# A change to a kernel

A Trainium2 kernel in Tile for eight cores. Each change is traced through the code before it is run; then its result is given, and at the end why.

## The inputs

From the reference program:

~~~python
kernel_name = 'mk_seq_preln_d1_jaxref_r8_ee496f'
~~~

The reference program's inputs, by name, type and shape, before any split over the cores:

~~~text
L0_attn_x: bfloat16 [1, 2048, 256]
L0_attn_Wq: bfloat16 [256, 256]
L0_attn_bq: bfloat16 [256]
L0_attn_Wk: bfloat16 [256, 64]
L0_attn_bk: bfloat16 [64]
L0_attn_Wv: bfloat16 [256, 64]
L0_attn_bv: bfloat16 [64]
L0_attn_Wo: bfloat16 [256, 256]
L0_attn_bo: bfloat16 [256]
L0_ffn_gate_w: bfloat16 [64, 256]
L0_ffn_experts_w1: bfloat16 [64, 176, 256]
L0_ffn_experts_w2: bfloat16 [64, 256, 176]
L0_ffn_shared_gate_up: bfloat16 [704, 256]
L0_ffn_shared_down: bfloat16 [256, 352]
~~~

## The kernel

This version passes the check below.

~~~python
import numpy as np
import ml_dtypes
import concourse.bass as bass
import concourse.tile as tile
from concourse import mybir
F32 = mybir.dt.float32
BF = mybir.dt.bfloat16
I32 = mybir.dt.int32
ACT = mybir.ActivationFunctionType
ALU = mybir.AluOpType
AX = mybir.AxisListType
NEG = -1.0e30
EPS = 1e-5
SHIFT = 60.0
SH = ("core_a", "core_b", "hbm")
def input_shard_spec():
    return {
        "L0_ffn_experts_w1": (SH, None, None),
        "L0_ffn_experts_w2": (SH, None, None),
    }
def _tables():
    freqs = 10000.0 ** (-(np.arange(0, 256, 2, dtype=np.float32) / np.float32(256)))
    freqs = freqs[:8].astype(np.float32)
    tab = np.zeros((8, 128, 514), np.float32)
    msk = np.zeros((8, 128, 384), np.float32)
    p = np.arange(128)
    d = p % 32
    isk = d >= 16
    m = (d % 16) // 2
    r = p % 32
    sgn = np.where(d % 2 == 0, -1.0, 1.0)
    for c in range(8):
        t = (8 * np.arange(256) + c).astype(np.float32)
        ang = (t[None, :] * freqs[m][:, None]).astype(np.float32)
        tab[c, :, 0:256] = np.where(isk[:, None], np.cos(ang), 1.0)
        tab[c, :, 256:512] = np.where(isk[:, None], np.sin(ang) * sgn[:, None], 0.0)
        tab[c, :, 512] = isk
        tab[c, :, 513] = d == 0
        ck = np.repeat(np.arange(8), 32)
        ik = np.tile(np.arange(32), 8)
        msk[c, :, 0:256] = np.where(
            (8 * ik + ck)[None, :] > (8 * r + c)[:, None], NEG, 0.0)
        ck = np.repeat(np.arange(8), 16)
        ik = np.tile(np.arange(16), 8)
        msk[c, :, 256:384] = np.where(
            ((8 * ik + ck)[None, :] > (8 * r + c)[:, None]) & (r < 16)[:, None], NEG, 0.0)
    fix = np.zeros((128, 128 + 128 + 64), np.float32)
    fix[:, 0:128] = np.eye(128)
    fix[:, 128:256] = (r[:, None] == (np.arange(128) % 32)[None, :])
    fix[:, 256:320] = (r[:, None] == (np.arange(64) % 16)[None, :])
    return tab, msk.astype(ml_dtypes.bfloat16), fix.astype(ml_dtypes.bfloat16)
SWAP = [i ^ 1 for i in range(32)]
SUMS = [16 + (i % 16) for i in range(32)]
CH = [128, 128, 96]
PIECES = [(0, 2), (2, 4), (4, 8), (8, 11)]
def kernel(tc, ins, outs):
    nc = tc.nc
    V, S, G, T, Y = nc.vector, nc.scalar, nc.gpsimd, nc.tensor, nc.sync
    x_in = ins["L0_attn_x"]
    out = outs[0]
    tab_np, msk_np, fix_np = _tables()
    tab_d = nc.inline_tensor(tab_np.reshape(1024, 514), name="tabs")
    msk_d = nc.inline_tensor(msk_np.reshape(1024, 384), name="masks")
    fix_d = nc.inline_tensor(fix_np, name="fixed")
    with tc.sbuf_pool(name="const", bufs=1) as cp, \
            tc.sbuf_pool(name="work", bufs=2) as wp, \
            tc.psum_pool(name="psS", bufs=2) as psS, \
            tc.psum_pool(name="psP", bufs=2) as psP, \
            tc.psum_pool(name="psY", bufs=1) as psY, \
            tc.psum_pool(name="psV", bufs=1) as psV:
        def big(dtype=F32, shape=(128, 2, 512)):
            return psS.tile(list(shape), dtype, name="S", tag="S")
        def ph_(dtype=F32, shape=(128, 512)):
            return psP.tile(list(shape), dtype, name="P", tag="P")
        def one(dtype=F32, shape=(128, 512)):
            return psP.tile(list(shape), dtype, name="M", tag="P")
        y0 = psY.tile([128, 256], F32, name="y0")
        pid = Y.partition_id()
        xt = cp.tile([128, 2, 256], BF, name="xt")
        xv = x_in[0].rearrange("(a p c) h -> p a c h", a=2, p=128, c=8)
        Y.dma_start(out=xt[:].unsqueeze(2), in_=xv[:, :, bass.ds(pid, 1), :])
        wk0 = cp.tile([128, 2, 64], BF, name="wk0")
        wv0 = cp.tile([128, 2, 64], BF, name="wv0")
        wq0 = cp.tile([128, 2, 256], BF, name="wq0")
        fix = cp.tile([128, 320], BF, name="fix")
        S.dma_start(out=fix[:], in_=fix_d[:, :])
        S.dma_start(out=wk0[:], in_=ins["L0_attn_Wk"].rearrange("(k p) n -> p k n", p=128))
        S.dma_start(out=wv0[:], in_=ins["L0_attn_Wv"].rearrange("(k p) n -> p k n", p=128))
        S.dma_start(out=wq0[:], in_=ins["L0_attn_Wq"].rearrange("(k p) n -> p k n", p=128))
        tab = cp.tile([128, 514], F32, name="tab")
        Y.dma_start(out=tab[:], in_=tab_d[bass.ds(pid * 128, 128), :])
        msk = cp.tile([128, 384], BF, name="msk")
        Y.dma_start(out=msk[:], in_=msk_d[bass.ds(pid * 128, 128), :])
        w1r = cp.tile([128, 11, 256], BF, name="w1r", tag="R1")
        w1v = ins["L0_ffn_experts_w1"].rearrange("e i h -> (e i) h").rearrange("(p u) h -> p u h", u=11)
        Y.dma_start(out=w1r[:], in_=w1v)
        w2r = cp.tile([128, 2, 8, 176], BF, name="w2r", tag="R2")
        w2v = ins["L0_ffn_experts_w2"].rearrange("e (k p) i -> p k e i", p=128)
        for k in range(2):
            Y.dma_start(out=w2r[:, k], in_=w2v[:, k])
        wo = cp.tile([128, 4, 256], BF, name="wo")
        gwr = cp.tile([64, 256], BF, name="gwr")
        sur = cp.tile([128, 6, 256], BF, name="sur")
        sdr = cp.tile([128, 2, 352], BF, name="sdr")
        gu = ins["L0_ffn_shared_gate_up"]
        ident = fix[:, 0:128]
        oh1 = fix[:, 128:256]
        oh2 = fix[:, 256:320]
        V.memset(y0[:], 0.0)
        wrm = cp.tile([128, 512], BF, name="wrm")
        V.memset(wrm[:], 0.0)
        wkv = cp.tile([128, 2, 4, 32], BF, name="wkv")
        wq = cp.tile([128, 2, 4, 4, 32], BF, name="wq")
        V.memset(wq[:], 0.0)
        bkv = cp.tile([1, 4, 32], BF, name="bkv")
        bq = cp.tile([1, 4, 4, 32], BF, name="bq")
        V.memset(bq[:], 0.0)
        ones = cp.tile([1, 256], BF, name="ones")
        V.memset(ones[:], 1.0)
        cst = cp.tile([128, 4], F32, name="cst")
        V.memset(cst[:, 0:1], 0.0)
        V.memset(cst[:, 1:2], -SHIFT)
        V.memset(cst[:, 2:4], -0.5)
        S.dma_start(out=bkv[:, :, 16:32], in_=ins["L0_attn_bk"].rearrange("(g d) -> g d", g=4).unsqueeze(0))
        S.dma_start(out=bkv[:, :, 0:16], in_=ins["L0_attn_bv"].rearrange("(g d) -> g d", g=4).unsqueeze(0))
        bqs = cp.tile([1, 256], BF, name="bqs")
        S.dma_start(out=bqs[:], in_=ins["L0_attn_bq"][:].unsqueeze(0))
        G.tensor_copy(out=bq[:, :, :, 16:32], in_=bqs[:].rearrange("o (g h d) -> o h g d", g=4, h=4))
        S.preload_act_table_set("exp_and_others")
        G.memset(wo[:], 0.0)
        V.tensor_copy(out=wkv[:, :, :, 0:16], in_=wv0[:].rearrange("p k (g d) -> p k g d", g=4))
        V.tensor_copy(out=wkv[:, :, :, 16:32], in_=wk0[:].rearrange("p k (g d) -> p k g d", g=4))
        for k in range(2):
            V.tensor_copy(out=wq[:, k, :, :, 16:32], in_=wq0[:, k, :].rearrange("p (g h d) -> p h g d", g=4, h=4))
        def warm(n):
            mw = big()[:, 0]
            for i in range(n):
                T.matmul(mw, lhsT=wrm[:, 0:128], rhs=wrm[:], start=True, stop=True)
        warm(14)
        for g in range(4):
            Y.dma_start(out=wo[32 * g:32 * g + 16, :, :],
                        in_=ins["L0_attn_Wo"][64 * g:64 * g + 64, :].rearrange("(h d) n -> d h n", d=16))
        Y.dma_start(out=wo[16:32, 0, :], in_=ins["L0_attn_bo"][:].unsqueeze(0).broadcast_to([16, 256]))
        Y.dma_start(out=gwr[:], in_=ins["L0_ffn_gate_w"][:, :])
        for half in range(2):
            base = 352 * half
            Y.dma_start(out=sur[:, 3 * half:3 * half + 2, :],
                        in_=gu[base:base + 256, :].rearrange("(k p) h -> p k h", p=128))
            Y.dma_start(out=sur[0:96, 3 * half + 2, :], in_=gu[base + 256:base + 352, :])
        Y.dma_start(out=sdr[:], in_=ins["L0_ffn_shared_down"].rearrange("(k p) i -> p k i", p=128))
        esel = cp.tile([64, 64, 16], BF, name="esel")
        G.tensor_copy(out=esel[:], in_=ident[0:64, 0:64].unsqueeze(2).broadcast_to([64, 64, 16]))
        def layernorm(srcs, dsts, tag):
            n = len(srcs)
            st = wp.tile([128, n, 6], F32, name="lnst", tag=f"lnst{tag}")
            mv = wp.tile([128, n, 2], F32, name="lnmv", tag=f"lnmv{tag}")
            rs = wp.tile([128, 2, n], F32, name="lnrs", tag=f"lnrs{tag}")
            for i in range(n):
                V.bn_stats(out=st[:, i], in_=srcs[i])
            for i in range(n):
                V.bn_aggr(out=mv[:, i], in_=st[:, i])
            V.tensor_scalar_add(out=rs[:, 0], in0=mv[:, :, 1], scalar1=EPS)
            G.tensor_tensor(out=rs[:, 1], in0=rs[:, 0], in1=cst[:, 2:2 + n], op=ALU.pow)
            for i in range(n):
                V.tensor_scalar(out=dsts[i], in0=srcs[i], scalar1=mv[:, i, 0:1], scalar2=rs[:, 1, i:i + 1],
                                op0=ALU.subtract, op1=ALU.mult)
        groups = [list(range(8))]
        kvm = cp.tile([128, 256], BF, name="kvm")
        kva = cp.tile([128, 8, 256], BF, name="kva")
        wpk = cp.tile([128, 11, 512], BF, name="wpk")
        wall = [cp.tile([128, 8, 512 * (e - s)], BF, name=f"wall{s}") for s, e in PIECES]
        ym = [cp.tile([128, 256], BF, name=f"ym{a}") for a in range(2)]
        ya = [cp.tile([128, 8, 256], BF, name=f"ya{a}") for a in range(2)]
        NP = len(PIECES)
        with tc.collective(replica_groups=groups,
                           shared_outs=[kva[:]] + [w[:] for w in wall] + [y[:] for y in ya],
                           sems=3 + NP) as cc:
            xn = cp.tile([128, 2, 256], BF, name="xn", tag="XN")
            xT = cp.tile([128, 2, 256], BF, name="xT")
            layernorm([xt[:, 0, :], xt[:, 1, :]], [xn[:, 0, :], xn[:, 1, :]], "0")
            pt = one(BF, (128, 2, 2, 128))
            for a in range(2):
                for k in range(2):
                    T.transpose(pt[:, k, a, :], xn[:, a, 128 * k:128 * k + 128], ident)
            V.tensor_copy(out=xT[:], in_=pt[:].rearrange("p k a t -> p k (a t)"))
            cosT, sinT = tab[:, 0:256], tab[:, 256:512]
            pkv = one(F32, (128, 256))[:]
            for k in range(2):
                T.matmul(pkv, lhsT=wkv[:, k].rearrange("p g d -> p (g d)"), rhs=xT[:, k, :],
                         start=(k == 0), stop=False)
            T.matmul(pkv, lhsT=bkv[:].rearrange("p g d -> p (g d)"), rhs=ones[:], start=False, stop=True)
            t0 = wp.tile([128, 256], F32, name="t0", bufs=1)
            t1 = wp.tile([128, 256], F32, name="t1", bufs=1)
            V.stream_shuffle(out=t1[:], in_=pkv, mask=SWAP)
            V.tensor_tensor(out=t0[:], in0=pkv, in1=cosT, op=ALU.mult)
            V.tensor_tensor(out=t1[:], in0=t1[:], in1=sinT, op=ALU.mult)
            V.tensor_tensor(out=kvm[:], in0=t0[:], in1=t1[:], op=ALU.add)
            cc.remote_dma_broadcast_einops(kva[:], kvm[:], remote_sem=cc.sems[0],
                                           repeat="R p f -> S p R f")
            cc.wait_inc(cc.sems[0], 16, acquire=[kva[:]])
            q1 = cp.tile([128, 8, 4, 32], BF, name="q1")
            q2 = cp.tile([128, 8, 4, 32], BF, name="q2")
            q0a = wp.tile([128, 4, 128], F32, name="q0a", bufs=1)
            q0b = wp.tile([128, 4, 128], F32, name="q0b", bufs=1)
            def qproj(a):
                pq = ph_()[:]
                sl = slice(128 * a, 128 * a + 128)
                pq3 = pq.rearrange("p (h t) -> p h t", h=4)
                for h in range(4):
                    for k in range(2):
                        T.matmul(pq3[:, h, :], lhsT=wq[:, k, h].rearrange("p g d -> p (g d)"),
                                 rhs=xT[:, k, sl], start=(k == 0), stop=False)
                    T.matmul(pq3[:, h, :], lhsT=bq[:, h].rearrange("p g d -> p (g d)"),
                             rhs=ones[:, 0:128], start=False, stop=True)
                cosb = cosT[:, sl].unsqueeze(1).broadcast_to([128, 4, 128])
                sinb = sinT[:, sl].unsqueeze(1).broadcast_to([128, 4, 128])
                V.stream_shuffle(out=q0b[:].rearrange("p h t -> p (h t)"), in_=pq, mask=SWAP)
                V.tensor_tensor(out=q0a[:], in0=pq3, in1=cosb, op=ALU.mult)
                V.tensor_tensor(out=q0b[:], in0=q0b[:], in1=sinb, op=ALU.mult)
                V.tensor_tensor(out=q1[:, 4 * a:4 * a + 4].rearrange("p b h i -> p h b i"),
                                in0=q0a[:].rearrange("p h (b i) -> p h b i", b=4),
                                in1=q0b[:].rearrange("p h (b i) -> p h b i", b=4), op=ALU.add)
            qproj(0)
            def wtrans(u0):
                n = min(2, 11 - u0)
                o = ph_(BF, (128, 2, 512))
                for i in range(n):
                    u = u0 + i
                    for k in range(2):
                        T.transpose(o[:, i, 128 * k:128 * k + 128], w1r[:, u, 128 * k:128 * k + 128], ident)
                    for k in range(2):
                        T.transpose(o[:, i, 256 + 128 * k:384 + 128 * k],
                                    w2r[:, k].rearrange("p e (r u) -> p (e r) u", u=11)[:, :, u], ident)
                S.copy(wpk[:, u0:u0 + n, :], o[:, 0:n, :])
            for i, (us, ue) in enumerate(PIECES):
                for u in range(us, ue, 2):
                    wtrans(u)
                cc.remote_dma_broadcast_einops(wall[i][:], wpk[:, us:ue, :].rearrange("p u f -> p (u f)"),
                                               remote_sem=cc.sems[1 + i], repeat="R p f -> S p R f")
                cc.wait_inc(cc.sems[1 + i], 16, acquire=[wall[i][:]])
            kau = cp.tile([128, 16, 8, 16], BF, name="kau", tag="R1")
            vau = cp.tile([128, 16, 4, 32], BF, name="vau", tag="R2")
            vre = cp.tile([128, 16, 8, 16], BF, name="vre")
            mpad = cp.tile([128, 8, 4, 32], BF, name="mpad")
            G.memset(mpad[:], 0.0)
            kv5 = kva[:].rearrange("p c (j i) -> p j c i", i=16)
            def p1_step(b, g):
                r = slice(32 * g, 32 * g + 32)
                if b == 0:
                    ck, ni, cs = 8, 32, 1
                else:
                    ck, ni, cs = 2, 32 * b + 32, 4
                mb = one()
                o = mb[:, 0:ck * ni].rearrange("p (c i) -> p c i", c=ck)
                T.matmul(o, lhsT=q1[r, b].rearrange("p h i -> p (h i)"),
                         rhs=kva[r, ::cs, 0:ni], start=True, stop=False)
                T.matmul(o[:, :, ni - 32:ni], lhsT=oh1[r, :],
                         rhs=msk[r, 0:256].rearrange("p (c i) -> p c i", c=8)[:, ::cs],
                         start=False, stop=True)
                V.tensor_reduce(out=mpad[:, b, g, 0:1], in_=mb[:, 0:ck * ni], axis=AX.X, op=ALU.max, negate=True)
            def p1_fin(b):
                mt = one(BF, (128, 128))
                T.transpose(mt[:], mpad[:, b].rearrange("p g d -> p (g d)"), ident)
                V.tensor_tensor(out=q2[:, b], in0=mt[:].rearrange("p (h i) -> p h i", h=4),
                                in1=q1[:, b], op=ALU.add)
            def p1_steps(b):
                return [lambda g=g: p1_step(b, g) for g in range(4)] + [lambda: p1_fin(b)]
            on = cp.tile([128, 4, 256], BF, name="on")
            sr = cp.tile([128, 2, 4, 128], F32, name="sr")
            pvs = {}
            def qk(b, js, gp, bias):
                nj = 2 * b + 2
                s2 = big()
                pb = wp.tile([128, 2, 512], BF, name="pb", tag="pb", bufs=6)
                n = 0
                for jj, j in enumerate(js):
                    lh = j == nj - 1
                    w = 64 if lh else 128
                    for gg in range(2):
                        r = slice(64 * gp + 32 * gg, 64 * gp + 32 * gg + 32)
                        qs = q2[r, b, :, 16:32] if lh else q2[r, b]
                        T.matmul(s2[:, gg, 128 * jj:128 * jj + w].rearrange("p (h i) -> p h i", h=4),
                                 lhsT=kau[r, j].rearrange("p c i -> p (c i)"), rhs=qs,
                                 start=True, stop=(j < nj - 2))
                    if j >= nj - 2:
                        for gg in range(2):
                            r = slice(64 * gp + 32 * gg, 64 * gp + 32 * gg + 32)
                            o = s2[:, gg, 128 * jj:128 * jj + w]
                            o = o if lh else o.rearrange("p (h i) -> p h i", h=4)[:, :, 0:16]
                            rh = oh2[r, :] if lh else oh2[r, :].rearrange("p (h i) -> p h i", h=4)
                            T.matmul(o, lhsT=msk[r, 256:384], rhs=rh, start=False, stop=True)
                    n += w
                S.activation(pb[:, :, 0:n], s2[:, :, 0:n], ACT.Exp, bias=bias)
                return pb
            def pvmm(b, js, pbs):
                nj = 2 * b + 2
                if js[0] == 0:
                    pvs[b] = psV.tile([128, 256], F32, name="pv", tag="pv")
                    V.memset(pvs[b][:, 0:128], 0.0)
                pv = pvs[b][:, 0:128]
                for jj, j in enumerate(js):
                    lh = j == nj - 1
                    w = 64 if lh else 128
                    for g in range(4):
                        o = pv[32 * g:32 * g + 32, :]
                        o = o.rearrange("p (h i) -> p h i", h=4)[:, :, 16:32] if lh else o
                        rh = pbs[g // 2][:, g % 2, 128 * jj:128 * jj + w]
                        rh = rh.rearrange("p (h i) -> p h i", h=4) if lh else rh
                        T.matmul(o, lhsT=vau[:, j, g, :], rhs=rh, start=False, stop=lh,
                                 skip_group_check=True)
                if js[-1] == nj - 1:
                    bb = b % 4
                    pc = wp.tile([128, 128], F32, name="pvc")
                    V.tensor_copy(out=pc[:], in_=pv)
                    V.stream_shuffle(out=sr[:, 0, bb], in_=pc[:], mask=SUMS)
                    V.reciprocal(out=sr[:, 1, bb], in_=sr[:, 0, bb])
                    V.tensor_tensor(out=on[:, :, 32 * b:32 * b + 32], in0=pc[:].rearrange("p (h i) -> p h i", h=4),
                                    in1=sr[:, 1, bb].rearrange("p (h i) -> p h i", h=4), op=ALU.mult)
            x2 = cp.tile([128, 2, 256], F32, name="x2")
            xn2 = cp.tile([128, 2, 256], BF, name="xn2", tag="XN")
            xT2 = cp.tile([128, 2, 256], BF, name="xT2")
            cbs = cp.tile([128, 8, 256], BF, name="cbs")
            suT = cp.tile([128, 2, 704], BF, name="suT")
            sdT = cp.tile([128, 3, 256], BF, name="sdT")
            gT = cp.tile([128, 2, 64], BF, name="gT")
            def post(a, scale):
                sl = slice(128 * a, 128 * a + 128)
                pa = one(F32, (128, 256))[:]
                for h in range(4):
                    T.matmul(pa, lhsT=on[:, h, sl], rhs=wo[:, h, :], start=(h == 0), stop=(h == 3))
                V.tensor_tensor(out=x2[:, a, :], in0=pa, in1=xt[:, a, :], op=ALU.add)
                layernorm([x2[:, a, :]], [xn2[:, a, :]], f"p{a}")
                p2 = one(BF, (128, 2, 128))[:]
                for k in range(2):
                    T.transpose(p2[:, k, :], xn2[:, a, 128 * k:128 * k + 128], ident)
                V.tensor_copy(out=xT2[:, :, sl], in_=p2)
                pl = one(F32, (128, 64))[:]
                for k in range(2):
                    T.matmul(pl, lhsT=xT2[:, k, sl], rhs=gT[:, k, :], start=(k == 0), stop=(k == 1))
                lg = wp.tile([128, 64], F32, name="lg")
                V.tensor_copy(out=lg[:], in_=pl)
                t8 = wp.tile([128, 8], F32, name="t8")
                V.max(out=t8[:], in_=lg[:])
                nm = wp.tile([128, 1], F32, name="nm")
                V.tensor_scalar_mul(out=nm[:], in0=t8[:, 0:1], scalar1=-1.0)
                ex = wp.tile([128, 64], F32, name="ex")
                S.activation(ex[:], lg[:], ACT.Exp, bias=nm[:])
                cu = wp.tile([128, 64], F32, name="cu")
                sm = wp.tile([128, 2], F32, name="sm")
                V.scalar_tensor_tensor(out=cu[:], in0=lg[:], scalar=t8[:, 5:6], in1=ex[:],
                                       op0=ALU.is_ge, op1=ALU.mult, accum_out=sm[:, 0:1])
                V.reciprocal(out=sm[:, 1:2], in_=sm[:, 0:1])
                cb = wp.tile([128, 64], BF, name="cb")
                V.tensor_scalar(out=cb[:], in0=cu[:], scalar1=sm[:, 1:2], scalar2=scale, op0=ALU.mult, op1=ALU.mult)
                pc_ = one(BF, (128, 128))
                T.transpose(pc_[0:64, :], cb[:], ident)
                cT = wp.tile([64, 128], BF, name="cT")
                V.tensor_copy(out=cT[:], in_=pc_[0:64, :])
                for hf in range(2):
                    pc = one(F32, (128, 4, 128))
                    for g in range(4):
                        e0 = 8 * (4 * hf + g)
                        T.matmul(pc[:, g, :], lhsT=esel[:, e0:e0 + 8, :].rearrange("p e r -> p (e r)"), rhs=cT[:],
                                 start=True, stop=True)
                    V.tensor_copy(out=cbs[:, 4 * hf:4 * hf + 4, sl], in_=pc[:])
            def wsl(g, u):
                i = [k for k, (s, e) in enumerate(PIECES) if s <= u < e][0]
                o = 512 * (u - PIECES[i][0])
                return wall[i][:, g, o:o + 512]
            yps = [y0[:], None]
            started = [True, False]
            def down(a, lhs, rhs, last=False):
                T.matmul(yps[a], lhsT=lhs, rhs=rhs, start=not started[a], stop=last, skip_group_check=True)
                started[a] = True
            def shared_up(a):
                sl = slice(128 * a, 128 * a + 128)
                hs = wp.tile([128, 3, 128], BF, name="hss", bufs=1)
                pg = [ph_()[:], ph_()[:]]
                for half in range(2):
                    for q in range(3):
                        n = CH[q]
                        o = 352 * half + 128 * q
                        for k in range(2):
                            T.matmul(pg[half][0:n, 128 * q:128 * q + 128], lhsT=suT[:, k, o:o + n],
                                     rhs=xT2[:, k, sl], start=(k == 0), stop=(k == 1))
                for (p, c0, c1) in ((128, 0, 256), (96, 256, 384)):
                    sg = wp.tile([128, 384], F32, name="sg", bufs=1)
                    h3 = hs[:].rearrange("p q t -> p (q t)")
                    if a == 0:
                        S.activation(sg[0:p, c0:c1], pg[0][0:p, c0:c1], ACT.Tanh, scale=0.5)
                        V.scalar_tensor_tensor(out=sg[0:p, c0:c1], in0=sg[0:p, c0:c1], scalar=1.0,
                                               in1=pg[0][0:p, c0:c1], op0=ALU.add, op1=ALU.mult)
                        V.tensor_tensor(out=h3[0:p, c0:c1], in0=sg[0:p, c0:c1], in1=pg[1][0:p, c0:c1], op=ALU.mult)
                    else:
                        S.activation(sg[0:p, c0:c1], pg[0][0:p, c0:c1], ACT.Silu)
                        V.scalar_tensor_tensor(out=h3[0:p, c0:c1], in0=sg[0:p, c0:c1], scalar=2.0,
                                               in1=pg[1][0:p, c0:c1], op0=ALU.mult, op1=ALU.mult)
                def fin():
                    for q in range(3):
                        n = CH[q]
                        down(a, hs[0:n, q, :], sdT[0:n, q, :])
                return fin
            def ffn_up(a, u, g0, ng, ph):
                sl = slice(128 * a, 128 * a + 128)
                ph3 = ph.rearrange("p (g t) -> p g t", g=ng)
                for i in range(ng):
                    w = wsl(g0 + i, u)
                    for k in range(2):
                        T.matmul(ph3[:, i, :], lhsT=w[:, 128 * k:128 * k + 128], rhs=xT2[:, k, sl],
                                 start=(k == 0), stop=(k == 1))
                if ng == 8:
                    hc = wp.tile([128, ng, 128], BF, name="hc8", tag="pb", bufs=6)
                    hd = wp.tile([128, ng, 128], BF, name="hd8", tag="pb", bufs=6)
                else:
                    hc = wp.tile([128, ng, 128], BF, name="hc", bufs=3)
                    hd = wp.tile([128, ng, 128], BF, name="hd", bufs=2)
                if a == 0:
                    hb = wp.tile([128, ng, 128], F32, name="hb", bufs=2)
                    S.activation(hb[:, 0:ng], ph3, ACT.Tanh, scale=0.5)
                    V.scalar_tensor_tensor(out=hd[:, 0:ng], in0=hb[:, 0:ng], scalar=1.0, in1=ph3,
                                           op0=ALU.add, op1=ALU.mult)
                else:
                    S.activation(hd[:, 0:ng], ph3, ACT.Silu)
                V.tensor_tensor(out=hc[:, 0:ng], in0=hd[:, 0:ng], in1=cbs[:, g0:g0 + ng, sl], op=ALU.mult)
                def fin(last=False):
                    for i in range(ng):
                        down(a, hc[:, i, :], wsl(g0 + i, u)[:, 256:512], last and i == ng - 1)
                return fin
            p1_order = [3, 2, 1, 0, 7, 6, 5, 4]
            for f in p1_steps(3):
                f()
            V.tensor_scalar(out=kau[:, 0:8], in0=kv5[:, 0:8], scalar1=tab[:, 512:513], scalar2=tab[:, 513:514],
                            op0=ALU.mult, op1=ALU.add)
            G.tensor_copy(out=vre[:, 0:8], in_=kv5[:, 0:8])
            G.memset(vau[:], 1.0)
            def vtrans(h):
                pv_ = ph_(BF, (128, 8, 128))[:]
                for j in range(8):
                    T.transpose(pv_[:, j, :], vre[:, 8 * h + j].rearrange("p c i -> p (c i)"), ident)
                V.tensor_copy(out=vau[:, 8 * h:8 * h + 8, :, 0:16],
                              in_=pv_.rearrange("p j (g d) -> p j g d", g=4)[:, :, :, 0:16])
            vtrans(0)
            side = []
            side += p1_steps(2) + p1_steps(1) + p1_steps(0)
            side.append(lambda: qproj(1))
            def late_keys():
                V.tensor_scalar(out=kau[:, 8:16], in0=kv5[:, 8:16], scalar1=tab[:, 512:513],
                                scalar2=tab[:, 513:514], op0=ALU.mult, op1=ALU.add)
                G.tensor_copy(out=vre[:, 8:16], in_=kv5[:, 8:16])
                vtrans(1)
            side.append(late_keys)
            def shared_prep1():
                for k in range(2):
                    o_ = ph_(BF, (128, 1024))
                    for q in range(6):
                        n = CH[q % 3]
                        o = 352 * (q // 3) + 128 * (q % 3)
                        T.transpose(o_[:, o:o + n], sur[0:n, q, 128 * k:128 * k + 128], ident[0:n, 0:n])
                    V.tensor_copy(out=suT[:, k, :], in_=o_[:, 0:704])
            def shared_prep2():
                o_ = ph_(BF, (128, 1024))
                for q in range(3):
                    n = CH[q]
                    for k in range(2):
                        T.transpose(o_[0:n, 256 * q + 128 * k:256 * q + 128 * k + 128],
                                    sdr[:, k, 128 * q:128 * q + n], ident)
                for k in range(2):
                    T.transpose(o_[:, 768 + 64 * k:832 + 64 * k], gwr[:, 128 * k:128 * k + 128], ident[0:64, 0:64])
                V.tensor_scalar_mul(out=sdT[:, 0:2, :], in0=o_[:, 0:512].rearrange("p (q n) -> p q n", q=2),
                                    scalar1=0.5)
                V.tensor_scalar_mul(out=sdT[0:96, 2, :], in0=o_[0:96, 512:768], scalar1=0.5)
                V.tensor_copy(out=gT[:], in_=o_[:, 768:896].rearrange("p (k n) -> p k n", k=2))
                V.tensor_scalar_mul(out=wo[:], in0=wo[:], scalar1=1.0 / 16.0)
            side += p1_steps(7)
            side += [shared_prep1, shared_prep2]
            side += p1_steps(6)
            def pairs(bs):
                return [(b, list(range(j0, min(j0 + 4, 2 * b + 2)))) for b in bs for j0 in range(0, 2 * b + 2, 4)]
            work0, work1 = pairs((3, 2, 1, 0)), pairs((7, 6, 5, 4))
            work = work0 + work1
            side += p1_steps(5) + p1_steps(4)
            need = {2: 5, 1: 10, 0: 15, 7: 22, 6: 29, 5: 34, 4: 39}
            ffn0 = [(u, 4 * h) for u in range(11) for h in range(2)]
            pend = []
            def ffn0_step():
                if ffn0:
                    u, g0 = ffn0.pop(0)
                    pend.append(ffn_up(0, u, g0, 4, ph_()[:]))
                if len(pend) > 2:
                    pend.pop(0)()
            st = {"done": 0}
            def advance(upto):
                while st["done"] < min(upto, len(side)):
                    side[st["done"]]()
                    st["done"] += 1
            hist = []
            hold = 4
            for i, (b, js) in enumerate(work):
                if js[0] == 0 and b in need:
                    advance(need[b])
                pbs = [qk(b, js, 0, cst[:, 1:2])]
                advance(st["done"] + 2)
                if i > len(work0) + 2 and len(ffn0) > hold:
                    ffn0_step()
                pbs.append(qk(b, js, 1, cst[:, 1:2]))
                advance(st["done"] + 2)
                hist.append((b, js, pbs))
                if len(hist) > 1:
                    pvmm(*hist.pop(0))
                if i == len(work0) + 1:
                    post(0, 0.5)
                    pend.append(shared_up(0))
                if i > len(work0) + 2 and len(ffn0) > hold:
                    ffn0_step()
            while hist:
                pvmm(*hist.pop(0))
            post(1, 1.0)
            while ffn0 or pend:
                ffn0_step() if ffn0 else pend.pop(0)()
            yps[1] = psV.tile([128, 256], F32, name="y1", tag="pv")[:]
            ov = out[0].rearrange("(a p c) h -> p a c h", a=2, p=128, c=8)
            def send(a):
                V.tensor_tensor(out=ym[a][:], in0=yps[a], in1=x2[:, a, :], op=ALU.add)
                cc.remote_dma_broadcast_einops(ya[a][:], ym[a][:], remote_sem=cc.sems[1 + NP + a],
                                               repeat="R p f -> S p R f")
                cc.wait_inc(cc.sems[1 + NP + a], 16, acquire=[ya[a][:]])
                Y.dma_start(out=ov[:, a], in_=ya[a][:])
            send(0)
            pend.append(shared_up(1))
            for u in range(11):
                if u % 3 == 2:
                    for g0 in (0, 4):
                        pend.append(ffn_up(1, u, g0, 4, ph_()[:]))
                else:
                    pend.append(ffn_up(1, u, 0, 8, big()[:].rearrange("p a b -> p (a b)")))
                while len(pend) > 2:
                    pend.pop(0)()
            while pend:
                f = pend.pop(0)
                f(True) if not pend else f()
            send(1)
~~~

## The check

Each version is built for the chip and then run in the instruction-level simulator with its race detector on. The run must end, and the outputs must be finite and agree with the reference within bounds. A version can fail by a data race, a semaphore race, a deadlock, NaN or inf, wrong values, a read of memory that it has not written, or a refusal by the build. The simulator fills memory that was never written with NaN and refuses most reads of bytes that still belong to an earlier tile. Tile gives a tile its slot at its first write; tiles of one tag take their slots in the order in which the code first writes them, while other ready work may be reordered; a deadlock over slots is found when the kernel is built.

## Change 1, to the kernel above

~~~diff
--- before.py
+++ after.py
@@ -106,7 +106,6 @@
         ident = fix[:, 0:128]
         oh1 = fix[:, 128:256]
         oh2 = fix[:, 256:320]
-        V.memset(y0[:], 0.0)
         wrm = cp.tile([128, 512], BF, name="wrm")
         V.memset(wrm[:], 0.0)
         wkv = cp.tile([128, 2, 4, 32], BF, name="wkv")
@@ -221,9 +220,10 @@
                                 in0=q0a[:].rearrange("p h (b i) -> p h b i", b=4),
                                 in1=q0b[:].rearrange("p h (b i) -> p h b i", b=4), op=ALU.add)
             qproj(0)
+            qproj(1)
             def wtrans(u0):
                 n = min(2, 11 - u0)
-                o = ph_(BF, (128, 2, 512))
+                o = big(BF, (128, 4, 512))
                 for i in range(n):
                     u = u0 + i
                     for k in range(2):
@@ -238,35 +238,35 @@
                 cc.remote_dma_broadcast_einops(wall[i][:], wpk[:, us:ue, :].rearrange("p u f -> p (u f)"),
                                                remote_sem=cc.sems[1 + i], repeat="R p f -> S p R f")
                 cc.wait_inc(cc.sems[1 + i], 16, acquire=[wall[i][:]])
-            kau = cp.tile([128, 16, 8, 16], BF, name="kau", tag="R1")
+            kau = cp.tile([128, 16, 8, 16], BF, name="kau")
             vau = cp.tile([128, 16, 4, 32], BF, name="vau", tag="R2")
-            vre = cp.tile([128, 16, 8, 16], BF, name="vre")
+            vre = cp.tile([128, 16, 8, 16], BF, name="vre", tag="R3")
             mpad = cp.tile([128, 8, 4, 32], BF, name="mpad")
             G.memset(mpad[:], 0.0)
             kv5 = kva[:].rearrange("p c (j i) -> p j c i", i=16)
-            def p1_step(b, g):
-                r = slice(32 * g, 32 * g + 32)
-                if b == 0:
-                    ck, ni, cs = 8, 32, 1
-                else:
-                    ck, ni, cs = 2, 32 * b + 32, 4
-                mb = one()
-                o = mb[:, 0:ck * ni].rearrange("p (c i) -> p c i", c=ck)
-                T.matmul(o, lhsT=q1[r, b].rearrange("p h i -> p (h i)"),
-                         rhs=kva[r, ::cs, 0:ni], start=True, stop=False)
-                T.matmul(o[:, :, ni - 32:ni], lhsT=oh1[r, :],
-                         rhs=msk[r, 0:256].rearrange("p (c i) -> p c i", c=8)[:, ::cs],
-                         start=False, stop=True)
-                V.tensor_reduce(out=mpad[:, b, g, 0:1], in_=mb[:, 0:ck * ni], axis=AX.X, op=ALU.max, negate=True)
+            def p1_step(b, g0, ng):
+                ck, ni, cs = (8, 32, 1) if b == 0 else (2, 32 * b + 32, 4)
+                mb = one(F32, (128, ng, 512 // ng))
+                for gg in range(ng):
+                    r = slice(32 * (g0 + gg), 32 * (g0 + gg) + 32)
+                    o = mb[:, gg, 0:ck * ni].rearrange("p (c i) -> p c i", c=ck)
+                    T.matmul(o, lhsT=q1[r, b].rearrange("p h i -> p (h i)"),
+                             rhs=kva[r, ::cs, 0:ni], start=True, stop=False)
+                    T.matmul(o[:, :, ni - 32:ni], lhsT=oh1[r, :],
+                             rhs=msk[r, 0:256].rearrange("p (c i) -> p c i", c=8)[:, ::cs],
+                             start=False, stop=True)
+                V.tensor_reduce(out=mpad[:, b, g0:g0 + ng, 0], in_=mb[:, :, 0:ck * ni], axis=AX.X, op=ALU.max,
+                                negate=True)
             def p1_fin(b):
                 mt = one(BF, (128, 128))
                 T.transpose(mt[:], mpad[:, b].rearrange("p g d -> p (g d)"), ident)
                 V.tensor_tensor(out=q2[:, b], in0=mt[:].rearrange("p (h i) -> p h i", h=4),
                                 in1=q1[:, b], op=ALU.add)
             def p1_steps(b):
-                return [lambda g=g: p1_step(b, g) for g in range(4)] + [lambda: p1_fin(b)]
+                ng = 2 if b < 4 else 1
+                return [lambda g=g: p1_step(b, g, ng) for g in range(0, 4, ng)] + [lambda: p1_fin(b)]
             on = cp.tile([128, 4, 256], BF, name="on")
-            sr = cp.tile([128, 2, 4, 128], F32, name="sr")
+            sr = cp.tile([128, 2, 4, 128], F32, name="sr", tag="R3")
             pvs = {}
             def qk(b, js, gp, bias):
                 nj = 2 * b + 2
@@ -296,7 +296,6 @@
                 nj = 2 * b + 2
                 if js[0] == 0:
                     pvs[b] = psV.tile([128, 256], F32, name="pv", tag="pv")
-                    V.memset(pvs[b][:, 0:128], 0.0)
                 pv = pvs[b][:, 0:128]
                 for jj, j in enumerate(js):
                     lh = j == nj - 1
@@ -306,7 +305,7 @@
                         o = o.rearrange("p (h i) -> p h i", h=4)[:, :, 16:32] if lh else o
                         rh = pbs[g // 2][:, g % 2, 128 * jj:128 * jj + w]
                         rh = rh.rearrange("p (h i) -> p h i", h=4) if lh else rh
-                        T.matmul(o, lhsT=vau[:, j, g, :], rhs=rh, start=False, stop=lh,
+                        T.matmul(o, lhsT=vau[:, j, g, :], rhs=rh, start=(j == 0), stop=lh,
                                  skip_group_check=True)
                 if js[-1] == nj - 1:
                     bb = b % 4
@@ -314,7 +313,7 @@
                     V.tensor_copy(out=pc[:], in_=pv)
                     V.stream_shuffle(out=sr[:, 0, bb], in_=pc[:], mask=SUMS)
                     V.reciprocal(out=sr[:, 1, bb], in_=sr[:, 0, bb])
-                    V.tensor_tensor(out=on[:, :, 32 * b:32 * b + 32], in0=pc[:].rearrange("p (h i) -> p h i", h=4),
+                    G.tensor_tensor(out=on[:, :, 32 * b:32 * b + 32], in0=pc[:].rearrange("p (h i) -> p h i", h=4),
                                     in1=sr[:, 1, bb].rearrange("p (h i) -> p h i", h=4), op=ALU.mult)
             x2 = cp.tile([128, 2, 256], F32, name="x2")
             xn2 = cp.tile([128, 2, 256], BF, name="xn2", tag="XN")
@@ -368,7 +367,7 @@
                 o = 512 * (u - PIECES[i][0])
                 return wall[i][:, g, o:o + 512]
             yps = [y0[:], None]
-            started = [True, False]
+            started = [False, False]
             def down(a, lhs, rhs, last=False):
                 T.matmul(yps[a], lhsT=lhs, rhs=rhs, start=not started[a], stop=last, skip_group_check=True)
                 started[a] = True
@@ -440,15 +439,14 @@
                 V.tensor_copy(out=vau[:, 8 * h:8 * h + 8, :, 0:16],
                               in_=pv_.rearrange("p j (g d) -> p j g d", g=4)[:, :, :, 0:16])
             vtrans(0)
+            for f in p1_steps(2):
+                f()
             side = []
-            side += p1_steps(2) + p1_steps(1) + p1_steps(0)
-            side.append(lambda: qproj(1))
-            def late_keys():
-                V.tensor_scalar(out=kau[:, 8:16], in0=kv5[:, 8:16], scalar1=tab[:, 512:513],
-                                scalar2=tab[:, 513:514], op0=ALU.mult, op1=ALU.add)
-                G.tensor_copy(out=vre[:, 8:16], in_=kv5[:, 8:16])
-                vtrans(1)
-            side.append(late_keys)
+            side += p1_steps(1) + p1_steps(0)
+            V.tensor_scalar(out=kau[:, 8:16], in0=kv5[:, 8:16], scalar1=tab[:, 512:513],
+                            scalar2=tab[:, 513:514], op0=ALU.mult, op1=ALU.add)
+            G.tensor_copy(out=vre[:, 8:16], in_=kv5[:, 8:16])
+            vtrans(1)
             def shared_prep1():
                 for k in range(2):
                     o_ = ph_(BF, (128, 1024))
@@ -456,7 +454,7 @@
                         n = CH[q % 3]
                         o = 352 * (q // 3) + 128 * (q % 3)
                         T.transpose(o_[:, o:o + n], sur[0:n, q, 128 * k:128 * k + 128], ident[0:n, 0:n])
-                    V.tensor_copy(out=suT[:, k, :], in_=o_[:, 0:704])
+                    S.copy(suT[:, k, :], o_[:, 0:704])
             def shared_prep2():
                 o_ = ph_(BF, (128, 1024))
                 for q in range(3):
@@ -471,15 +469,13 @@
                 V.tensor_scalar_mul(out=sdT[0:96, 2, :], in0=o_[0:96, 512:768], scalar1=0.5)
                 V.tensor_copy(out=gT[:], in_=o_[:, 768:896].rearrange("p (k n) -> p k n", k=2))
                 V.tensor_scalar_mul(out=wo[:], in0=wo[:], scalar1=1.0 / 16.0)
-            side += p1_steps(7)
-            side += [shared_prep1, shared_prep2]
-            side += p1_steps(6)
+            for bb in (7, 6, 5, 4):
+                side += p1_steps(bb)
             def pairs(bs):
                 return [(b, list(range(j0, min(j0 + 4, 2 * b + 2)))) for b in bs for j0 in range(0, 2 * b + 2, 4)]
             work0, work1 = pairs((3, 2, 1, 0)), pairs((7, 6, 5, 4))
             work = work0 + work1
-            side += p1_steps(5) + p1_steps(4)
-            need = {2: 5, 1: 10, 0: 15, 7: 22, 6: 29, 5: 34, 4: 39}
+            need = {1: 3, 0: 6, 7: 11, 6: 16, 5: 21, 4: 26}
             ffn0 = [(u, 4 * h) for u in range(11) for h in range(2)]
             pend = []
             def ffn0_step():
@@ -494,7 +490,7 @@
                     side[st["done"]]()
                     st["done"] += 1
             hist = []
-            hold = 4
+            hold = 6
             for i, (b, js) in enumerate(work):
                 if js[0] == 0 and b in need:
                     advance(need[b])
@@ -507,6 +503,9 @@
                 hist.append((b, js, pbs))
                 if len(hist) > 1:
                     pvmm(*hist.pop(0))
+                if i == 2:
+                    shared_prep1()
+                    shared_prep2()
                 if i == len(work0) + 1:
                     post(0, 0.5)
                     pend.append(shared_up(0))
~~~

### Trace

1. Hunks in the diff's order.
   - The `y0` memset goes; `started` becomes `[False, False]`.
   - `qproj(1)` moves up beside `qproj(0)`.
   - `wtrans` takes its PSUM tile from tag `S` instead of `P`.
   - `kau` leaves tag `R1`; `vre` and `sr` now share tag `R3`.
   - `p1_step(b, g0, ng)` puts `ng` heads' scores in one PSUM bank, with `ng = 2` for `b < 4`.
   - The `pv` memset goes, and `start=(j == 0)` replaces `start=False`.
   - The `on` product moves to GpSimd.
   - `p1_steps(2)` and the late keys run before the loop; `side` and `need` are recounted.
   - `suT` is copied by ScalarE; the shared preparation runs at `i == 2`; `hold` is 6.

2. `y0` without its memset. Is every element overwritten first? The first entry of `pend` is `shared_up(0)`, whose `fin` starts with `q = 0`, `n = 128`: `down(0, hs[0:128, 0, :], sdT[0:128, 0, :])`. Its output is all 128 partitions by 256 columns, with `start=True`. Later calls have `start=False` and add. `y0` is the only tile of `psY`, so no other group clears those bits. This closes on `started[a] = True`.

3. `qproj(1)` early. It reads `xT`, `wq`, `bq`, `ones` and `tab`, all written above it. It reuses `q0a` and `q0b`, whose reuse Tile orders from the access history, and fills `q1[:, 4:8]`, first read by `p1_step` for `b >= 4`. No missing writer.

4. `wtrans` in `big(BF, (128, 4, 512))`. Size: 4*512*2 = 4096 bytes, equal to the default 2*512*4. PSUM totals 4 banks for `S`, 2 for `P`, 1 for `y0` and 1 for `pv`, which is 8. Only `i` = 0 and 1 are written (bytes 0 to 2047, one bank), and `o[:, 0:n, :]` reads exactly those. For the last unit, `u0 = 10`, `n = 1`. Fine.

5. Slots and space. `kau` adds 16*8*16*2 = 4096 bytes of its own, while `sr` (2*4*128*4 = 4096) folds into `vre`'s 4096, so the sum is unchanged. Could `sr` wait for ever on `vre`? The accesses of `vre` are the two `G.tensor_copy` calls and the transposes of `vtrans(0)` and `vtrans(1)`, all now issued before the work loop. `sr` is first written by `V.stream_shuffle(out=sr[:, 0, bb], ...)` inside the loop. No access to `vre` follows, so no cycle. `vau` takes `R2` after the last `w2r` read in `wtrans`.

6. `p1_step` shapes. For `b = 3`: `ck, ni, cs = 2, 128, 4`, `ng = 2`, `mb` is (128, 2, 256) F32, and 2*128 = 256 columns fit. `b = 0` gives 8*32 = 256, `b = 1` gives 128, `b = 2` gives 192; `b = 7` with `ng = 1` gives 512. The reduce takes [128, ng, n] to `mpad[:, b, g0:g0 + ng, 0]`, which is [128, ng]. Shapes agree.

7. `p1_step` accumulation bits. `mb` is 2*256*4 = 2048 bytes, exactly one bank. For `gg = 0` the scores matmul (`start=True`) and the mask matmul (`start=False`) are both issued before the `start=True` of `gg = 1`. That clear touches bits only, and the `gg = 0` sum is already complete in issue order. In value terms this holds.

8. `p1_step` concurrency. Which part of the array does each matmul use? First trip, `b = 3`, `g0 = 0`:
   - `gg = 0`: `r = slice(0, 32)`, so K = 32 on array rows 0 to 31.
   - `gg = 1`: `r = slice(32, 64)`, so K = 32 on rows 32 to 63.

   Both have `lhsT=q1[r, b]` with 128 columns, so both write all four quadrants of the same bank. The Trainium skill, on its TensorE page, says that matmuls in distinct row groups run concurrently, starting about 4 ns apart. Its PSUM page says different row tiles may not access one bank at the same time, that software must order them, and that a collision raises an error or gives silently wrong sums.

   Does anything order the `gg = 0` mask matmul, `lhsT=oh1[r, :]` on rows 0 to 31, before the `gg = 1` scores matmul? Both are TensorE instructions on one tile. Between them there is only queue order; Tile adds no wait between two TensorE instructions on one tile, and row tiles writing into one bank are the case it leaves to the author. No read of `mb` stands between them either: the `tensor_reduce` comes after the whole `for gg` loop. The removed code called `mb = one()` for each `g`, so each row tile had its own PSUM tile, and two live tiles never share a bank. `qk` keeps that separation, with `s2[:, gg, ...]` one bank per `gg`. Second trip, `g0 = 2`: rows 64 to 95 against 96 to 127, the same conflict. It repeats for `b` = 2, 1 and 0, while `b >= 4` has `ng = 1` and is free of it. This is an unordered pair of writes to one PSUM bank.

9. `pv` with `start=(j == 0)`. For each `g`, the output `pv[32*g:32*g+32, :]` is one quadrant, and clearing goes by bank and quadrant. At `j = 0`, `lh` is false even for `b = 0` (`nj = 2`), so all 128 columns are overwritten before the narrow `lh` matmul adds. These matmuls have K = 128 and differ only in column tile, which may share a bank. Closed.

10. GpSimd product. `pc`, `sr` and `on` are all SBUF tiles, so no PSUM operand reaches GpSimd. `S.copy(suT[:, k, :], o_[:, 0:704])` reads PSUM on ScalarE, which is legal; pieces at 0, 128, 256, 352, 480 and 608 cover 704.

11. Counts. `side` is 3 + 3, then four times 5: 3, 6, 11, 16, 21, 26, matching `need`. `work0` has 6 entries, so the preparation at `i == 2` precedes `post(0)` at `i == 7`, and the `wo` scaling precedes its first read. `hold = 6` only leaves more for the closing `while`.

12. Weighing. The one fault found is step 8, present at the first `p1_steps(3)`, before any output exists. Values would agree if the writes were serial, so the race check is the place where it should show: two row tiles writing one bank with nothing between them. The forecast is a PSUM bank conflict; the remaining doubt is whether the checker treats queue order on TensorE as enough.

Verdict before the run: it fails with a data race (chance of passing: 24 in 100).

### Result

The version failed with a data race.

~~~text
concourse.bass_interp.WorkerRaceCondition: Worker process crashed during simulation: 1 (exit code 1), 5 (exit code 1), 6 (exit code 1), 7 (exit code 1), 8 (exit code 1)
Worker 1 raised bass_rust.PsumBankConflict: PSUM bank conflict (core 0): PE WRITE(M_352) and the earlier PE WRITE(M_352) both use PSUM bank 4, partitions 0-31, and nothing orders them: the earlier instruction is PE instruction #182 and engine PE is only synchronized with PE instructions through #154. PSUM collision: two Tensor Engine matmuls from different row tiles (stationary operands at SBUF partitions 0 and 32, tiling mode 32x128) write the same PSUM bank quadrant (partitions 0-127 and 0-127) without ordering. The PE array runs different row tiles of one tiling mode concurrently; on trn2 t [cut]
Prior Instruction I-354 :  PE Matmult wait:S[DMAHW6_88]>=16 out=[dt.float32@M_352_set+96:[[512, 128], [128, 2], [1, 32]]] in=[dt.bfloat16@msk_127_set:[[384, 32], [128, 2], [1, 32]], dt.bfloat16@fix_120_set+128:[[320, 32], [1, 128]]] start_tensor_calc=False stop_tensor_calc=True tile_size=(32, 128) tile_position=(0, 0) ldweights=False  layer=timed_kernel
Current Instruction I-355 :  PE Matmult out=[dt.float32@M_352_set+256:[[512, 128], [1, 256]]] in=[dt.bfloat16@kva_192_set+65536:[[2048, 32], [1024, 2], [1, 128]], dt.bfloat16@q1_236_set+33152:[[1024, 32], [1, 128]]] start_tensor_calc=True stop_tensor_calc=False tile_size=(32, 128) tile_position=(32, 0) ldweights=False  layer=timed_kernel
Prior Instruction Traceback:
File "kernel.py", line 430, in kernel
f()
File "kernel.py", line 267, in <lambda>
return [lambda g=g: p1_step(b, g, ng) for g in range(0, 4, ng)] + [lambda: p1_fin(b)]
File "kernel.py", line 255, in p1_step
T.matmul(o[:, :, ni - 32:ni], lhsT=oh1[r, :],
Current Instructio
~~~

## Trying a fix

Step 8 found it. I-354 is `b = 3`, `gg = 0`'s mask matmul (`M_352_set+96`, position (0, 0)); I-355 is `gg = 1`'s scores matmul (`+256`, position (32, 0)). Both write bank 4; PE is synchronized only through #154, short of #182. Each row tile needs its own bank.

~~~diff
--- before.py
+++ after.py
@@ -247,5 +247,5 @@
             def p1_step(b, g0, ng):
                 ck, ni, cs = (8, 32, 1) if b == 0 else (2, 32 * b + 32, 4)
-                mb = one(F32, (128, ng, 512 // ng))
+                mb = big() if ng == 2 else one(F32, (128, 1, 512))
                 for gg in range(ng):
                     r = slice(32 * (g0 + gg), 32 * (g0 + gg) + 32)
~~~

With `ng = 2` each `mb[:, gg]` is 512 F32 columns, a whole bank, as in `qk`, and one reduce still serves both heads. Tag `S` stays at 4096 bytes, so PSUM stays at 8 banks. Each tile is released by its reduce before the step's successor needs a third slot, so no slot cycle appears. `b >= 4` is unchanged. What remains is a fault that the early stop hid, such as the `pv` start flags or tag `R3`. Chance of passing: 84 in 100.

The patched version passed the check.

The pass confirms that a bank per row tile removes the conflict in every two-head step, and that no hidden fault fails the check; the patched version was not run on a chip. The patch cures the fault and keeps one reduce for two heads. It gives up the one-bank packing: the steps for `b` = 1 and 0 now share the two slots of tag `S` with `qk`. "Each row tile needs its own bank" in the try is stricter than the rule: a wait that orders the two row tiles' writes would also meet it.

## Why change 1 failed

The deciding rule is in the Trainium skill's PSUM page: different row tiles of one tiling mode may not write one bank and quadrant at the same time, and software must order them. Queue order is not enough. Before the change, `mb = one()` for each `g` gave each row tile its own PSUM tile, and two live tiles never share a bank.

The hazard is real on a chip too: for such writes that overlap, the skill gives a collision error (status 1004) at 4 or more fp32 columns per matmul, and these matmuls write 64 and 256.

The trace in hindsight. Step 8 decided it, with the right cause, and the message's pair is the first one it names, at `p1_steps(3)`. The doubt in step 12, whether the checker accepts queue order on TensorE, is settled for two row tiles of one tiling mode that write one bank and quadrant: it does not.

The message shows only that first pair. The later pairs that step 8 lists (`g0 = 2`, and `b` = 2, 1 and 0) follow from the same lines, and the patched version gives them separate banks as well. Its pass agrees with steps 2, 5, 9 and 11 on the `y0` and `pv` start flags, the tag `R3` and the counts in `need`.

To carry over. When a change packs matmuls of one tiling mode that use different 32-row groups of the array into one PSUM tile, check that no two row groups write the same bank and quadrant unless a wait or an explicit drain orders their writes, since queue order does not keep two row tiles apart and Tile adds no wait between two TensorE instructions on one tile. A 2 KiB bank for each row group is the simple way.
